# A change to a kernel

A Trainium2 kernel in raw Bass. Each change is traced through the code before it is run; then its result is given, and at the end why.

## The inputs

From the reference program:

~~~python
kernel_name = 'mk_conv_seq_d2_conv_nchw512_r4_d43c47'
~~~

The reference program's inputs, by name, type and shape:

~~~text
x: float32 [2, 128, 56, 56]
L0_conv_w_qs: float32 [128, 128]
L0_conv_b_qs: float32 [128]
L0_conv_w_vs: float32 [128, 128]
L0_conv_b_vs: float32 [128]
L0_conv_mix_w: float32 [2, 16]
L0_conv_w_out: float32 [128, 128]
L0_conv_bn_gamma: float32 [128]
L0_conv_bn_beta: float32 [128]
L1_conv_gamma: float32 [1, 128, 1, 1]
L1_conv_w_qkv: float32 [384, 128]
L1_conv_w_out: float32 [128, 128]
L1_conv_cpb_w0: float32 [32, 2]
L1_conv_cpb_b0: float32 [32]
L1_conv_cpb_w1: float32 [32, 32]
L1_conv_cpb_b1: float32 [32]
L1_conv_cpb_w2: float32 [8, 32]
L1_conv_cpb_b2: float32 [8]
~~~

## The kernel

This version passes the check below. Parts that the changes do not touch are left out, as marked.

~~~python
import numpy as np
import concourse.bass as bass
from concourse import mybir
from contextlib import ExitStack
F32, F16, BF16 = mybir.dt.float32, mybir.dt.float16, mybir.dt.bfloat16
ALU, ACT, AX = mybir.AluOpType, mybir.ActivationFunctionType, mybir.AxisListType
NB, C, H, W = 2, 128, 56, 56
N = H * W
HP = H // 2
NP = HP * HP
QB = 8 * W
ROWS8 = H // 8
QT = 2 * W
TILES = QB // QT
QT0 = 128
HD = 16
D = 2 * H - 1
DR = D + 1
TROWS = 4
TC = TROWS * D
ROUNDS = DR // (4 * TROWS)
BROWS = H + 7
MROWS = H + 6
SPLIT = 31
HALF = NP // 2
INV_BN = float(np.float32(1.0) / np.sqrt(np.float32(1.0 + 1e-5)))
LN_EPS = 1e-5
MAXROW = 48
QW, KW, VW, OW, BV, BQ, BK, WG = 0, 256, 512, 576, 704, 768, 770, 772
C_ID, C_SEL, C_FLIP, C_ONE, C_QM, C_KM, C_MEAN, C_EPS, CW = 0, 128, 132, 188, 189, 191, 193, 321, 322
S_W0Y, S_W0X, S_W1, S_W2, S_B0, S_B1, S_B2, S_WQ, S_BQ, S_GBN, S_BETA, S_GLN, SW = (
    0, 128, 256, 384, 512, 513, 514, 515, 643, 644, 645, 646, 647)
B_SUM, B_MEAN, B_LOG, B_TOP, B_EXP, B_DEN, B_GBN, BW = 0, 2, 4, 20, 28, 44, 52, 53
A_Q, A_K, A_QM, A_KM, AW = 0, 2, 4, 6, 8
NET = [(step - depth, depth) for step in range(ROUNDS + 2) for depth in (2, 1, 0) if 0 <= step - depth < ROUNDS]
NET_HIDDEN = [layer for layer in NET if layer[1] < 2]
RING, RING0, PV = 3, 4, 7
PRE, POST = 14, 16
GROUPS0, GROUPS1 = 4, 2
FIRST1 = NB * GROUPS0 * ROWS8
class Unit:
# ... lines 42 to 57 left out
    def queries(self, t):
        return QT0 // 2 if self.u == ROWS8 - 1 and t == 3 else QT0
UNITS = [Unit(i) for i in range(FIRST1 + NB * GROUPS1 * ROWS8)]
BASE = [0]
for unit in UNITS:
    BASE.append(BASE[-1] + unit.tiles)
STEPS = [(unit, kt) for unit in UNITS for kt in range(unit.tiles)]
LAST = len(STEPS)
class Plan:
    def __init__(self):
        self.pairs = {(s, w): [] for s in range(-PRE, LAST + POST) for w in "ab"}
        self.jobs = {(s, w): [] for s in range(-PRE, LAST + POST) for w in "ab"}
        self.deal_pairs()
        self.place_jobs()
        self.number()
    def start(self, i):
        return BASE[i] if i >= 0 else -7
    def window(self, unit):
        first, end = self.start(unit.i - 1) - 1, BASE[unit.i] - 1
        if not unit.biased and 0 < unit.u < ROWS8 - 1:
            return (first, end - 1) if unit.u % 2 else (first - 1, end)
        return first - (not unit.biased and unit.u > 0), end
    def deal_pairs(self):
        for unit in UNITS:
            places = [(s, w) for s in range(*self.window(unit)) for w in "ab"]
            for k, what in enumerate(unit.work):
                self.pairs[places[k * len(places) // len(unit.work)]].append((unit, k, *what))
    def place_jobs(self):
# ... lines 86 to 89 left out
        for unit in UNITS:
# ... lines 91 to 94 left out
            if unit.biased:
                put(BASE[i] - 10 if i > FIRST1 else BASE[i] - 1, "a", "s", i, 0)
                put(BASE[i] - 1, "a", "s", i, 1)
            else:
                put(BASE[i] - 1, "a", "s", i, 0)
            put(BASE[i + 1] + (8 if i >= FIRST1 else 7), "b", "o", i)
        for n in range(len(NET)):
            put(n, "b", "n", n)
        put(2, "a", "x", 0)
        put(4, "a", "x", 1)
        for group in range(1, len(UNITS) // ROWS8):
            first = UNITS[group * ROWS8]
            if not first.biased:
                at = BASE[first.i - 3]
                put(at, "b", "k", group, 0, 0)
                put(at + 2, "b", "k", group, 1, 0)
                put(at + 4, "b", "v", group, 0)
                continue
            before = range(BASE[first.i - 4], BASE[first.i - 2] + UNITS[first.i - 2].tiles - 3)
            todo = [("k", group, n, p) for n in range(7) for p in range(2)] + [("v", group, m) for m in range(4)]
            for k, job in enumerate(todo):
                put(before[k * len(before) // len(todo)], "b", *job)
        for b in range(NB):
            first = FIRST1 + b * GROUPS1 * ROWS8
            steps = range(BASE[first - 6], BASE[first - 4])
            for n in range(7):
                at = steps[2 * n * len(steps) // 14]
                put(at, "b", "m", b, n)
                put(at + 1, "b", "w", b, n)
    def number(self):
        self.ring, self.nth = {}, {}
        self.order, count = [], {}
        for s in range(-PRE, LAST + POST):
            for w in "ab":
                for unit, k, p, t, c in self.pairs[s, w]:
                    for r in range(2):
                        self.add(("c", unit.i, k, r), count)
                for job in self.jobs[s, w]:
                    self.add(job, count)
    def add(self, job, count):
        self.ring[job] = len(self.order)
        kind = "stack" if job[0] in "qk" else job[0]
        self.nth[job] = count.get(kind, 0)
        count[kind] = self.nth[job] + 1
        self.order.append(job)
    def last(self, kind, match):
        return max(self.nth[j] + 1 for j in self.order if j[0] in kind and match(j))
PLAN = Plan()
def bank_of(job):
    return RING0 + PLAN.ring[job] % RING
def build(nc, x, small, mixes, consts, wg0, wg1, out):
    ctx = ExitStack()
    with ctx:
        def sb(name, shape, dt=F32):
            return ctx.enter_context(nc.sbuf_tensor(name, shape, dt))
        def sem(name):
            return ctx.enter_context(nc.semaphore(name))
        src = [sb(f"src{b}", [C, N]) for b in range(NB)]
        xacc = sb("xacc", [C, NB * N])
        cst = sb("cst", [128, CW])
        sml = sb("sml", [128, SW])
        bar = sb("bar", [128, BW])
# ... lines 157 to 183 left out
        P = ctx.enter_context(nc.psum_tensor("P", [128, 8, 512], F32))
# ... lines 185 to 196 left out
        t_hi = nc.dram_tensor("t_hi", (8, DR * D), F16)
        t_lo = nc.dram_tensor("t_lo", (8, DR * D), F16)
        t_bf = nc.dram_tensor("t_bf", (8, DR * D), BF16)
        g_bias = nc.dram_tensor("g_bias", (8, QT, D * W), F16)
        g_max = nc.dram_tensor("g_max", (8, QT, (D - 1) * W), BF16)
        d_den = nc.dram_tensor("d_den", (4, QB), F32)
        d_rden = nc.dram_tensor("d_rden", (4, QB), F32)
# ... lines 204 to 219 left out
        st_made, exp_done, pv_done = sem("st_made"), sem("exp_done"), sem("pv_done")
        sums_made, den_out, den_in, rden_made, rden_out, rden_in = (sem(n) for n in (
            "sums_made", "den_out", "den_in", "rden_made", "rden_out", "rden_in"))
# ... lines 223 to 228 left out
        q_flat = q_stack[:, :, :].rearrange("k a n -> k (a n)")
        mean = cst[:, C_MEAN:C_MEAN + 128]
        IDLE0 = PLAN.last("k", lambda j: j[1] < NB * GROUPS0)
        def key_columns(group, p, n, rows):
            return keys[group % 2][rows, p, n * 512:(n + 1) * 512].rearrange("k (a c) -> k a c", c=64)[:, :, 0:W]
        def stack_source(job):
            if job[0] == "q":
                unit = UNITS[job[1]]
                return src[unit.b][:, unit.u * QB:(unit.u + 1) * QB], job[2], QB
            first = UNITS[job[1] * ROWS8]
            if first.biased:
                return src[first.b][:, job[2] * QB:(job[2] + 1) * QB], job[3], QB
            return pooled[first.b][:, job[2] * HALF:(job[2] + 1) * HALF], 0, HALF
        def group_of(job):
            return UNITS[job[1]].group if job[0] in "qso" else job[1]
        def is_biased(group):
            return group >= NB * GROUPS0
        def loads(group):
            nth = group // 2 + 1
            return 16 * (5 * min(nth, NB * GROUPS0 // 2) + max(0, nth - NB * GROUPS0 // 2))
        def load_group(eng, group):
            k = group % 2
            if is_biased(group):
                eng.dma_start(wg[k][:, :], wg1[(group - NB * GROUPS0) % GROUPS1]).then_inc(wg_loaded[k], 16)
                return
            packed = wg0[group % GROUPS0]
            eng.dma_start(wg[k][:, :], packed).then_inc(wg_loaded[k], 16)
            for s in range(4):
                p, r = s // 2, s % 2
                eng.dma_start(quarter[k][32 * s:32 * s + 24, :], packed[64 * r:64 * r + 24, BQ + p:BK + p + 1])\
                    .then_inc(wg_loaded[k], 16)
        block = ctx.enter_context(nc.Block())
        @block.sync
        def _(sp):
            sp.dma_start(cst[:, :], consts).then_inc(small_loaded, 16)
            sp.dma_start(src[0][:, :], x[0]).then_inc(x_loaded[0], 16)
            sp.dma_start(sml[:, :], small).then_inc(small_loaded, 16)
# ... lines 266 to 291 left out
            def stage_max(i, p):
                unit = UNITS[i]
                rows = g_max[4 * unit.g + 2 * p:4 * unit.g + 2 * p + 2, :, unit.u * QB:unit.u * QB + MROWS * W]
                sp.dma_start(mstage[0:QT, p, :, :], rows.rearrange("s p n -> p s n")).then_inc(mbias_in[p], 16)
            def stage_rows(i, lo, hi, arrived):
                unit = UNITS[i]
                rows = g_bias[4 * unit.g:4 * unit.g + 4, :, unit.u * QB + lo * W:unit.u * QB + hi * W]
                sp.dma_start(bstage[0:QT, :, lo * W:hi * W], rows.rearrange("s p n -> p s n")).then_inc(arrived, 16)
# ... lines 300 to 305 left out
            for i in range(FIRST1 - 1, len(UNITS)):
                k = i - FIRST1
                if i >= FIRST1 and k:
                    sp.wait_ge(lower_free, k)
                    stage_rows(i, 0, SPLIT, lower_in)
                if i + 2 < len(UNITS):
                    sp.wait_ge(neg_made[0], FIRST1 + k + 2)
                    stage_max(i + 2, 0)
                if i >= FIRST1 and i + 1 < len(UNITS):
                    sp.wait_ge(upper_free, k + 1)
                    stage_rows(i + 1, SPLIT, BROWS, upper_in)
                if i + 2 < len(UNITS):
                    sp.wait_ge(neg_made[1], k + 2)
                    stage_max(i + 2, 1)
                if i > FIRST1 and UNITS[i - 1].g == GROUPS1 - 1:
                    unit = UNITS[i - 1]
                    sp.wait_ge(added, i)
# ... lines 323 to 330 left out
        def _(pool):
            G = nc.gpsimd
# ... lines 333 to 339 left out
            G.iota(pos[:, 0, :], pattern=[[1, DR]], base=-(H - 1), channel_multiplier=0,
                   allow_small_or_imprecise_dtypes=True).then_inc(pos_made, 1)
            G.memset(vals0[0], 1.0)
            G.memset(vals0[1], 1.0).then_inc(cleared, 1)
            def scale_weights(group):
                k = group % 2
                pool.wait_ge(wg_loaded[k], loads(group))
                if is_biased(group):
                    qb, kb, n = wg[k][:, BQ:BQ + 2], wg[k][:, BK:BK + 2], 2
                    qm, km, one = (cst[:, c:c + 1] for c in (C_QM + 1, C_KM + 1, C_ONE))
                    G.tensor_scalar(wg[k][:, KW:KW + 256], wg[k][:, KW:KW + 256], HD ** -0.5, None, ALU.mult)
                else:
# ... lines 352 to 360 left out
            def weigh_output(group):
                first = UNITS[group * ROWS8]
                k, at = group % 2, 2 * first.g + first.b
                pool.wait_ge(pi_made, 1)
                G.tensor_scalar(wg[k][:, OW:OW + 128], wg[k][:, OW:OW + 128], pi[:, at:at + 1], None, ALU.mult)\
                    .then_inc(wout_ready, 1)
# ... lines 367 to 414 left out
            for unit in UNITS:
# ... lines 416 to 420 left out
                if i == FIRST1 + 1:
# ... lines 422 to 426 left out
                    pool.wait_ge(cleared, 5)
                if unit.u == 1 and 1 <= unit.group < len(UNITS) // ROWS8 - 1:
                    pool.wait_ge(yproj, unit.group * ROWS8)
                    load_group(pool, unit.group + 1)
# ... lines 431 to 435 left out
        def _(pe):
            mm = nc.tensor.matmul
            def free(job):
                n = PLAN.ring[job] - RING
# ... lines 440 to 459 left out
                elif last[1] == 0:
                    pe.wait_ge(pi_act, 1)
                else:
                    pe.wait_ge(pi_dve, 1)
            def first_pass(unit, k, p, t, c):
                if k == 0:
                    group = unit.group
                    pe.wait_ge(stacked, 1 + max(PLAN.nth["q", unit.i, int(unit.biased)],
                                                PLAN.last("k", lambda j: j[1] == group) - 1))
                elif not unit.biased and (p, t, c) == (1, 3, 0) and unit.u < ROWS8 - 1:
                    pe.wait_ge(stacked, 1 + PLAN.nth["q", unit.i + 1, 0])
                for r in range(2):
                    job = ("c", unit.i, k, r)
                    free(job)
                    if unit.biased:
                        o = P[0:QT, bank_of(job), 0:QB]
                        rows = slice(64 * r, 64 * r + 48)
                        mm(o.rearrange("q (a n) -> q a n", n=W), q_stack[rows, 2 * (unit.i % 2) + p, t * QT:(t + 1) * QT],
                           key_columns(unit.group, p, c, rows), start=True, stop=True).then_inc(scores_made, 1)
                    else:
                        h = 2 * p + r
                        rows = slice(32 * h, 32 * h + 24)
                        at, size = unit.slot * QB + unit.tile0 + t * QT0, unit.queries(t)
                        mm(P[0:size, bank_of(job), 0:HALF], q_flat[rows, at:at + size],
                           keys0[unit.group % 2][rows, c * HALF:(c + 1) * HALF], start=True, stop=True)\
                            .then_inc(scores_made, 1)
            def scores(s, p):
                unit, kt = STEPS[s]
                n = 2 * s + p
                if n >= 2:
                    pe.wait_ge(exp_done, n - 1)
                if kt == 0:
                    pe.wait_ge(shifted, 1 + PLAN.nth["s", unit.i, p if unit.biased else 0])
                for r in range(2):
                    if unit.biased:
                        rows = slice(64 * r, 64 * r + 49)
                        mm(P[:, 2 * p + r, 0:QB], keys[unit.group % 2][rows, p, kt * 128:(kt + 1) * 128],
                           q_two[unit.i % 2][rows, p, :], start=True, stop=False, skip_group_check=True)
                    else:
                        rows = slice(32 * (2 * p + r), 32 * (2 * p + r) + 25)
                        last = mm(P[0:QT, 2 * p + r, 0:QB], keys0[unit.group % 2][rows, kt * QT:(kt + 1) * QT],
                                  q_two[unit.i % 2][rows, 0, :], start=True, stop=True, skip_group_check=True)
                if not unit.biased:
                    last.then_inc(st_made, 1)
            def biases(s, p):
                unit, kt = STEPS[s]
                nth = unit.i - FIRST1 + 1
                if kt == 0 and p == 0:
                    pe.wait_ge(upper_in, 16 * nth)
                if H - 2 - 2 * kt in (SPLIT - 1, SPLIT - 2) and p == 0:
                    pe.wait_ge(lower_in, 16 * nth)
                for r in range(2):
                    for e in range(2):
                        at = (H - 1 - 2 * kt - e) * W
                        last = mm(P[64 * e:64 * e + W, 2 * p + r, 0:QB], flip[:, :],
                                  bstage[0:QT, 2 * p + r, at:at + QB], start=False, stop=True, skip_group_check=True)
                last.then_inc(st_made, 1)
            def values(s):
                unit, kt = STEPS[s]
                pe.wait_ge(exp_done, 2 * s + 2)
                if kt == 0:
                    pe.wait_ge(vals_made, PLAN.last("v", lambda j: j[1] == unit.group))
                    if unit.i:
                        pe.wait_ge(sums_made, unit.i)
                kr = unit.keys
                table = vals[unit.group % 2] if unit.biased else vals0[unit.group % 2]
                for h in range(4):
                    last = mm(P[32 * h:32 * h + HD + 1, PV, 0:QB], table[0:kr, kt, h, :], probs[0:kr, s % 3, h, :],
                              start=kt == 0, stop=kt == unit.tiles - 1, skip_group_check=True)
                    if h == 0 and unit.biased and kt == 16:
                        last.then_inc(upper_free, 1)
                    if h == 0 and unit.biased and kt == unit.tiles - 1:
                        last.then_inc(lower_free, 1)
                last.then_inc(pv_done, 1)
            def project(job):
                tokens, p, width = stack_source(job)
                group = group_of(job)
                first = UNITS[group * ROWS8]
                c = "qk".index(job[0])
                if first.biased:
                    at = (QW, KW)[c] + 128 * p
                    weights = wg[group % 2][:, at:at + 128]
                else:
                    weights = narrow[group % 2][:, c, :, :].rearrange("c s j -> c (s j)")
                pe.wait_ge(wg_ready, group + 1)
                if first.biased:
                    pe.wait_ge(ln_done, ROWS8 * (first.b + 1))
                elif job[0] == "k":
                    pe.wait_ge(pooled_made, first.b + 1)
                else:
                    pe.wait_ge(x_loaded[first.b], 16)
                free(job)
                mm(P[:, bank_of(job), 0:width], weights, tokens, start=True, stop=True)\
                    .then_inc(proj_made, 1)
            def project_values(job):
                _, group, m = job
                first = UNITS[group * ROWS8]
                if first.biased:
                    pe.wait_ge(ln_done, ROWS8 * (first.b + 1))
                else:
                    pe.wait_ge(pooled_made, first.b + 1)
                free(job)
                tokens = src[first.b] if first.biased else pooled[first.b]
                for slot in range(7):
                    for e in range(2 if first.biased else 1):
                        rows = W if first.biased else QT
                        at = (7 * m + slot) * QT + e * W
                        last = mm(P[64 * e:64 * e + rows, bank_of(job), 64 * slot:64 * slot + 64], tokens[:, at:at + rows],
                                  wg[group % 2][:, VW:VW + 64], start=True, stop=True)
                last.then_inc(vproj, 1)
            def turn_maxima(job):
                _, i, p = job
                unit = UNITS[i]
                pe.wait_ge(neg_made[p], 1 + (i - FIRST1 if p else i))
                free(job)
                bank = bank_of(job)
                slot = 2 * (i % 2) + p if unit.biased else unit.slot
                mm(P[:, bank, 0:QB], eye16[:, :], q_stack[:, slot, :], start=True, stop=False, skip_group_check=True)
                if unit.biased:
                    for t in range(TILES):
                        last = mm(P[:, bank, t * QT:(t + 1) * QT], negmax1[:, p, t, :], ident, start=False, stop=True,
                                  skip_group_check=True)
                else:
                    if unit.tile0:
                        mm(P[:, bank, 0:QT0 // 2], negmax0[:, (i - 1) % 2, 3, :], eye16[:, QT0 // 2:QT0], start=False,
                           stop=True, skip_group_check=True)
                    for t in range(unit.wide):
                        size, at = unit.queries(t), unit.tile0 + t * QT0
                        width = min(size, QB - at)
                        last = mm(P[:, bank, at:at + width], negmax0[0:size, i % 2, t, :], eye16[0:size, 0:width],
                                  start=False, stop=True, skip_group_check=True)
                last.then_inc(neg_turned, 1)
            def project_out(job):
                _, j = job
                unit = UNITS[j]
                if not unit.biased:
                    pe.wait_ge(wout_ready, unit.group + 1)
                pe.wait_ge(scaled_made, j + 1)
                free(job)
                mm(P[:, bank_of(job), 0:QB], wg[unit.group % 2][:, OW:OW + 128], scaled[:, :], start=True, stop=True)\
                    .then_inc(yproj, 1)
            def network(job):
                n = job[1]
                r, depth = NET[n]
                o = P[:, bank_of(job), 0:TC]
                if depth:
                    pe.wait_ge(net_dve, NET_HIDDEN.index((r, depth - 1)) + 1)
                    free(job)
                    w = (S_W1, S_W2)[depth - 1]
                    mm(o, sml[:, w:w + 128], lots[:, 2 + depth, 0:TC], start=True, stop=True).then_inc(net_mm, 1)
                else:
                    pe.wait_ge(pos_steps, 4)
                    free(job)
                    o = o.rearrange("h (a c) -> h a c", c=D)
                    rows = posq[:, 4 * r:4 * r + 4].unsqueeze(2).broadcast_to([128, TROWS, D])
                    mm(o, sml[:, S_W0Y:S_W0Y + 128], rows, start=True, stop=False)
                    mm(o, sml[0:1, S_W0X:S_W0X + 128], pos[0:1, 4, 0:D].unsqueeze(1).broadcast_to([1, TROWS, D]),
                       start=False, stop=True).then_inc(net_mm, 1)
            def mixture(job):
                bank = bank_of(job)
                if job[1] == 0:
                    pe.wait_ge(sums_of_x, 2)
                    free(job)
                    mm(P[:, bank, 0:2], sml[:, S_WQ:S_WQ + 128], bar[:, B_SUM:B_SUM + 2], start=True, stop=True)\
                        .then_inc(pi_mm, 1)
                else:
                    pe.wait_ge(mix_loaded, 16)
                    pe.wait_ge(pi_act, 1)
                    free(job)
                    for k in range(8):
                        last = mm(P[:, bank, 2 * k:2 * k + 2], mix[:, 128 * k:128 * k + 128], bar[:, B_MEAN:B_MEAN + 2],
                                  start=True, stop=True)
                    last.then_inc(pi_mm, 1)
            def moment(job):
                kind, b, n = job
                if kind == "m":
                    pe.wait_ge(added, GROUPS0 * ROWS8 * (b + 1))
                    free(job)
                    mm(P[:, bank_of(job), 0:QB], mean, xacc[:, b * N + n * QB:b * N + (n + 1) * QB], start=True, stop=True)\
                        .then_inc(ln_mean, 1)
                else:
                    pe.wait_ge(ln_sq, ROWS8 * b + n + 1)
                    free(job)
                    mm(P[:, bank_of(job), 0:QB], mean, lnt[:, 0, :], start=True, stop=True).then_inc(ln_var, 1)
            def beside(s, w):
                for job in PLAN.jobs[s, w]:
                    if job[0] in "qk":
                        project(job)
                    elif job[0] == "v":
                        project_values(job)
                    elif job[0] == "s":
                        turn_maxima(job)
                    elif job[0] == "o":
                        project_out(job)
                    elif job[0] == "n":
                        network(job)
                    elif job[0] == "x":
                        mixture(job)
                    else:
                        moment(job)
            pe.wait_ge(small_loaded, 32)
            pe.wait_ge(cleared, 1)
            for s in range(-PRE, LAST + POST):
                inside = 0 <= s < LAST
                biased = inside and STEPS[s][0].biased
                for p, w in enumerate("ab"):
                    if biased:
                        for pair in PLAN.pairs[s, w]:
                            first_pass(*pair)
                    if inside:
                        scores(s, p)
                    if biased:
                        biases(s, p)
                    else:
                        for pair in PLAN.pairs[s, w]:
                            first_pass(*pair)
                    beside(s, w)
                if 1 <= s <= LAST:
                    values(s - 1)
        @block.scalar
        def _(act):
            A = nc.scalar.activation
            act.wait_ge(small_loaded, 32)
            def residual(b):
                act.wait_ge(x_loaded[b], 16)
                A(xacc[:, b * N:(b + 1) * N], src[b][:, :], ACT.Identity, bias=sml[:, S_BETA:S_BETA + 1]).then_inc(xacc_made, 1)
            act.wait_ge(pos_steps, 1)
            A(pos[:, 2, :], pos[:, 1, :], ACT.Ln, bias=1.0).then_inc(logs_made, 1)
            def exponentials(s, p):
                unit, kt = STEPS[s]
                kr = unit.keys
                act.wait_ge(st_made, 2 * s + p + 1)
                if p == 0 and s >= 3:
                    act.wait_ge(pv_done, s - 2)
                A(probs[0:kr, s % 3, 2 * p:2 * p + 2, :], P[0:kr, 2 * p:2 * p + 2, 0:QB], ACT.Exp).then_inc(exp_done, 1)
            def high_part(job):
                _, p, width = stack_source(job)
                group, n = group_of(job), PLAN.nth[job]
                k, c = group % 2, "qk".index(job[0])
                act.wait_ge(proj_made, n + 1)
                if n >= 2:
                    act.wait_ge(stacked, n - 1)
                bias = biases[k][:, (A_QM, A_KM)[c] + p:(A_QM, A_KM)[c] + p + 1]
                if is_biased(group):
                    mask = cst[:, (C_QM, C_KM)[c] + 1:(C_QM, C_KM)[c] + 2]
                else:
                    mask = marks[:, 2 * c:2 * c + 1]
                A(high[:, n % 2, 0:width], P[:, bank_of(job), 0:width], ACT.Identity, bias=bias, scale=mask)\
                    .then_inc(high_made, 1)
            def shift(job):
                _, i, p = job
                act.wait_ge(neg_turned, PLAN.nth[job] + 1)
                A(q_two[i % 2][:, p, :], P[:, bank_of(job), 0:QB], ACT.Copy).then_inc(shifted, 1)
            def network(job):
                n = job[1]
                r, depth = NET[n]
                act.wait_ge(net_mm, n + 1)
                if r and depth < 2:
                    act.wait_ge(net_dve, NET_HIDDEN.index((r - 1, depth)) + 1)
                elif r:
                    act.wait_ge(table_made, 3 * r)
                b = (S_B0, S_B1, S_B2)[depth]
                A(lots[:, depth, 0:TC], P[:, bank_of(job), 0:TC], ACT.Identity, bias=sml[:, b:b + 1]).then_inc(net_act, 1)
            def mixture(job):
                if job[1] == 0:
                    act.wait_ge(pi_mm, 1)
                    A(bar[:, B_MEAN:B_MEAN + 2], P[:, bank_of(job), 0:2], ACT.Identity, bias=sml[:, S_BQ:S_BQ + 1],
                      scale=1.0 / N).then_inc(pi_act, 1)
                else:
                    act.wait_ge(pi_dve, 4)
                    A(bar[:, B_EXP:B_EXP + 16], bar[:, B_LOG:B_LOG + 16], ACT.Exp).then_inc(pi_act, 1)
            def moment(job):
                kind, b, n = job
                nth = ROWS8 * b + n
                if kind == "m":
                    act.wait_ge(ln_cent, nth + 1)
                    if nth:
                        act.wait_ge(ln_var, nth)
                    A(lnt[:, 0, :], src[b][:, n * QB:(n + 1) * QB], ACT.Square).then_inc(ln_sq, 1)
                else:
                    act.wait_ge(ln_var, nth + 1)
                    if nth:
                        act.wait_ge(ln_done, nth)
                    A(lnt[:, 1, :], P[:, bank_of(job), 0:QB], ACT.Ln, bias=cst[:, C_EPS:C_EPS + 1]).then_inc(ln_own, 1)
                    act.wait_ge(ln_own, nth + 1)
                    A(lnt[:, 1, :], lnt[:, 1, :], ACT.Exp, scale=-0.5).then_inc(ln_inv, 1)
            def beside(s, w):
                for job in PLAN.jobs[s, w]:
                    if job[0] in "qk":
                        high_part(job)
                    elif job[0] == "s":
                        shift(job)
                    elif job[0] == "n":
                        network(job)
                    elif job[0] == "x":
                        mixture(job)
                    elif job[0] in "mw":
                        moment(job)
            for s in range(-PRE, LAST + POST):
                for p, w in enumerate("ab"):
                    if 0 <= s < LAST:
                        exponentials(s, p)
                    if p == 0 and s - 1 in BASE[1:]:
                        j = BASE.index(s - 1) - 1
                        act.wait_ge(pv_done, s - 1)
                        if j >= 2:
                            act.wait_ge(scaled_made, j - 1)
                        A(sums[j % 2][:, :], P[:, PV, 0:QB], ACT.Copy).then_inc(sums_made, 1)
                    beside(s, w)
                if s in (1, 6):
                    residual(s // 6)
        @block.vector
        def _(dve):
            V = nc.vector
            def pool_source(b):
                img = src[b][:, :].rearrange("c (y x) -> c y x", x=W)
                px = pooled[b].rearrange("c (y x) -> c y x", x=HP)
                own = pool_steps[0]
                dve.wait_ge(x_loaded[b], 16)
                V.tensor_tensor(tall, img[:, :, 0::2], img[:, :, 1::2], ALU.add).then_inc(own, 1)
                dve.wait_ge(own, 1)
                V.tensor_tensor(tall[:, :, 1:HP], tall[:, :, 1:HP], img[:, :, 1:W - 2:2], ALU.add).then_inc(own, 1)
                dve.wait_ge(own, 2)
                V.tensor_tensor(px, tall[:, 0::2, :], tall[:, 1::2, :], ALU.add).then_inc(own, 1)
                dve.wait_ge(own, 3)
                V.tensor_tensor(px[:, 1:HP, :], px[:, 1:HP, :], tall[:, 1:H - 2:2, :], ALU.add).then_inc(own, 1)
                dve.wait_ge(own, 4)
                V.tensor_scalar(pooled[b], pooled[b], 1.0 / 9.0, None, ALU.mult).then_inc(own, 1)
                dve.wait_ge(own, 5)
                V.tensor_scalar(px[:, 0, :], px[:, 0, :], 1.5, None, ALU.mult).then_inc(own, 1)
                dve.wait_ge(own, 6)
                V.tensor_scalar(px[:, :, 0], px[:, :, 0], 1.5, None, ALU.mult).then_inc(pooled_made, 1)
            def first_pass(unit, k, p, t, c):
                if unit.biased and (t, c) == (0, 0):
                    dve.wait_ge(mbias_in[p], 16 * (unit.i - FIRST1 + 1))
                for r in range(2):
                    job = ("c", unit.i, k, r)
                    settle_stacks(PLAN.ring[job] - RING)
                    dve.wait_ge(scores_made, PLAN.nth[job] + 1)
                    if unit.biased:
                        end = (2 * t + H - 1 - 8 * c) * W + W - 1
                        bias = mstage[0:QT, p, r, end:end - QB:-1] if end >= QB else mstage[0:QT, p, r, end::-1]
                        V.tensor_tensor_reduce(out=junk[:, PLAN.nth[job] % 4, :], in0=P[0:QT, bank_of(job), 0:QB], in1=bias, scale=1.0,
                                               scalar=-3.0e38, op0=ALU.add, op1=ALU.max,
                                               accum_out=maxes1[:, p, t, r, c:c + 1]).then_inc(max_done, 1)
                    else:
                        size = unit.queries(t)
                        V.tensor_reduce(out=maxes0[0:size, unit.i % 2, t, 2 * p + r, c:c + 1],
                                        in_=P[0:size, bank_of(job), 0:HALF], op=ALU.max, axis=AX.X).then_inc(max_done, 1)
                if unit.biased and k + 1 in (len(unit.work) // 2, len(unit.work)):
                    dve.wait_ge(max_done, PLAN.nth["c", unit.i, k, 1] + 1)
                    if unit.i > FIRST1:
                        dve.wait_ge(neg_turned, PLAN.nth["s", unit.i - 1, p] + 1)
                    V.tensor_reduce(out=negmax1[:, p, :, 48::64], in_=maxes1[:, p, :, :, :], op=ALU.max, axis=AX.X,
                                    negate=True).then_inc(neg_made[p], 1)
                elif not unit.biased and k + 1 == len(unit.work):
                    dve.wait_ge(max_done, PLAN.nth["c", unit.i, k, 1] + 1)
                    if unit.i:
                        dve.wait_ge(neg_turned, PLAN.nth["s", unit.i - 1, 0] + 1)
                    n = unit.wide
                    V.tensor_reduce(out=negmax0[:, unit.i % 2, 0:n, 24::32], in_=maxes0[:, unit.i % 2, 0:n, :, :],
                                    op=ALU.max, axis=AX.X, negate=True).then_inc(neg_made[0], 1)
            def stack(job):
                _, p, width = stack_source(job)
                group, n = group_of(job), PLAN.nth[job]
                k = group % 2
                bank = P[:, bank_of(job), 0:width]
                rest = high[:, n % 2, 0:width]
                dve.wait_ge(high_made, n + 1)
                if job[0] == "q":
                    unit = UNITS[job[1]]
                    slot = 2 * (unit.i % 2) + p if unit.biased else unit.slot
                    o, bias = q_stack[:, slot, :], biases[k][:, A_Q + p:A_Q + p + 1]
                else:
                    bias = biases[k][:, A_K + p:A_K + p + 1]
                    if is_biased(group):
                        dve.wait_ge(cleared, 3 if k == 0 else 5)
                        o = key_columns(group, p, job[2], slice(0, 128))
                        bank, rest = (a.rearrange("k (a c) -> k a c", c=W) for a in (bank, rest))
                    else:
                        o = keys0[k][:, job[2] * HALF:(job[2] + 1) * HALF]
                V.scalar_tensor_tensor(out=o, in0=bank, scalar=bias, in1=rest, op0=ALU.add, op1=ALU.add)\
                    .then_inc(stacked, 1)
            waiting = []
            def settle_stacks(n):
                while waiting and PLAN.ring[waiting[0]] <= n:
                    job = waiting.pop(0)
                    if job[0] in "qk":
                        stack(job)
                    elif job[0] == "w":
                        normed(job)
                    elif job[0] == "n":
                        network(job)
                    else:
                        mixture_end()
            def place_values(job):
                _, group, m = job
                biased, k = UNITS[group * ROWS8].biased, group % 2
                dve.wait_ge(vproj, PLAN.nth[job] + 1)
                if biased:
                    dve.wait_ge(cleared, 3 if k == 0 else 5)
                for e in range(2 if biased else 1):
                    size = W if biased else QT
                    rows = slice(64 * e, 64 * e + size)
                    table = vals[k] if biased else vals0[k]
                    last = V.tensor_tensor(
                        table[rows, 7 * m:7 * m + 7, :, 0:HD],
                        P[rows, bank_of(job), 0:448].rearrange("k (a s d) -> k a s d", s=4, d=HD),
                        wg[k][rows, BV:BV + 64].rearrange("k (s d) -> k s d", d=HD).unsqueeze(1)
                        .broadcast_to([size, 7, 4, HD]), ALU.add)
                last.then_inc(vals_made, 1)
            def add_up(job):
                _, j = job
                unit = UNITS[j]
                dve.wait_ge(yproj, j + 1)
                if unit.u == 0 and not unit.biased:
                    dve.wait_ge(xacc_made, unit.b + 1)
                at = unit.b * N + unit.u * QB
# ... lines 878 to 899 left out
            def mixture_begin(job):
                dve.wait_ge(pi_mm, 2)
                V.tensor_copy(bar[:, B_LOG:B_LOG + 16], P[:, bank_of(job), 0:16]).then_inc(pi_dve, 1)
                dve.wait_ge(pi_dve, 1)
                V.tensor_tensor(bar[:, B_TOP:B_TOP + 8], bar[:, own], bar[:, partner], ALU.max).then_inc(pi_dve, 1)
                dve.wait_ge(pi_dve, 2)
                V.tensor_tensor(bar[:, own], bar[:, own], bar[:, B_TOP:B_TOP + 8], ALU.subtract).then_inc(pi_dve, 1)
                V.tensor_tensor(bar[:, partner], bar[:, partner], bar[:, B_TOP:B_TOP + 8], ALU.subtract).then_inc(pi_dve, 1)
            def mixture_end():
                dve.wait_ge(pi_act, 2)
                V.tensor_tensor(bar[:, B_DEN:B_DEN + 8], bar[:, B_EXP:B_EXP + 8], bar[:, B_EXP + 8:B_EXP + 16], ALU.add)\
                    .then_inc(pi_dve, 1)
                dve.wait_ge(pi_dve, 5)
                V.reciprocal(bar[:, B_TOP:B_TOP + 8], bar[:, B_DEN:B_DEN + 8]).then_inc(pi_dve, 1)
                dve.wait_ge(pi_dve, 6)
                V.tensor_tensor(pi[:, :], bar[:, B_EXP:B_EXP + 8], bar[:, B_TOP:B_TOP + 8], ALU.mult).then_inc(pi_made, 1)
            def centre(job):
                _, b, n = job
                dve.wait_ge(ln_mean, ROWS8 * b + n + 1)
                V.tensor_tensor(src[b][:, n * QB:(n + 1) * QB], xacc[:, b * N + n * QB:b * N + (n + 1) * QB],
                                P[:, bank_of(job), 0:QB], ALU.subtract).then_inc(ln_cent, 1)
            def normed(job):
                _, b, n = job
                cols = slice(n * QB, (n + 1) * QB)
                dve.wait_ge(ln_inv, ROWS8 * b + n + 1)
                V.scalar_tensor_tensor(out=src[b][:, cols], in0=src[b][:, cols], scalar=sml[:, S_GLN:S_GLN + 1],
                                       in1=lnt[:, 1, :], op0=ALU.mult, op1=ALU.mult).then_inc(ln_done, 1)
            def beside(s, w):
                for job in PLAN.jobs[s, w]:
                    settle_stacks(PLAN.ring[job] - RING)
                    if job[0] in "qkwn":
                        waiting.append(job)
                    elif job[0] == "v":
                        place_values(job)
                    elif job[0] == "o":
                        add_up(job)
                    elif job[0] == "m":
                        centre(job)
                    elif job == ("x", 1):
                        mixture_begin(job)
                        waiting.append(job)
            V.memset(P[:, PV, :], 0.0)
            V.memset(negmax0[:, :, :, :], 0.0)
            V.memset(negmax1[:, :, :, :], 0.0)
            dve.wait_ge(small_loaded, 32)
            V.tensor_copy(flip[:, :], cst[0:QT, C_FLIP:C_FLIP + W])
            V.tensor_copy(eye16[:, :], cst[:, C_ID:C_ID + 128])
            V.tensor_scalar(bar[:, B_GBN:B_GBN + 1], sml[:, S_GBN:S_GBN + 1], INV_BN, None, ALU.mult)
            pool_source(0)
# ... lines 949 to 952 left out
            for s in range(-PRE, LAST + POST):
# ... lines 954 to 963 left out
                if s == -2:
# ... lines 965 to 972 left out
                    last.then_inc(pos_steps, 1)
                for j in (j for j in range(len(UNITS)) if s == BASE[j + 1] + 3):
                    dve.wait_ge(den_in, 16 * (j + 1))
                    V.reciprocal(rden[:, :, :], den[:, :, :]).then_inc(rden_made, 1)
            settle_stacks(len(PLAN.order))
def kernel(**inputs):
# ... lines 979 to 1046 left out
    arrays = {"in_x": a['x'].reshape(NB, C, N), "in_small": small, "in_mixes": mixes.reshape(128, 1024),
              "in_consts": consts, "in_wg0": wg0, "in_wg1": wg1}
    nc = _bacc.Bacc("TRN2", target_bir_lowering=False, num_devices=1)
    args = [nc.dram_tensor(n, v.shape, _mybir.dt.from_np(v.dtype), kind="ExternalInput").ap() for n, v in arrays.items()]
    args.append(nc.dram_tensor("out_0", (NB, C, N), _mybir.dt.float32, kind="ExternalOutput").ap())
# ... lines 1052 to 1055 left out
~~~

## The check

Each version is built for the chip and then run in the instruction-level simulator with its race detector on. The run must end, and the outputs must be finite and agree with the reference within bounds. A version can fail by a data race, a semaphore race, a deadlock, NaN or inf, wrong values, a read of memory that it has not written, or a refusal by the build. The simulator fills memory that was never written with NaN and refuses most reads of bytes that still belong to an earlier tile.

## Change 1, to the kernel above

~~~diff
--- before.py
+++ after.py
@@ -657,6 +657,8 @@
                         mixture(job)
                     else:
                         moment(job)
+            def fill():
+                mm(P[:, PV, QB:QB + 64], mean, cst[:, 0:64], start=False, stop=True, skip_group_check=True)
             pe.wait_ge(small_loaded, 32)
             pe.wait_ge(cleared, 1)
             for s in range(-PRE, LAST + POST):
@@ -673,6 +675,8 @@
                     else:
                         for pair in PLAN.pairs[s, w]:
                             first_pass(*pair)
+                        if inside and s - 1 not in BASE[1:]:
+                            fill()
                     beside(s, w)
                 if 1 <= s <= LAST:
                     values(s - 1)
~~~

### Trace

1. Hunk 1 defines `fill()` on the tensor queue: one matmul with `mean` stationary ([128,128]) and `cst[:, 0:64]` moving, writing `P[:, PV, QB:QB + 64]`, which is bank 7, columns 448 to 511, on 128 partitions, with `start=False`, no increment and no wait. Hunk 2 calls it in the non-biased branch, after the first-pass pairs and before `beside`, for each of "a" and "b", when `inside and s - 1 not in BASE[1:]`.

2. Operands. `mean = cst[:, C_MEAN:C_MEAN + 128]` is defined in `build`, and `moment` already multiplies fp32 by it. K = 128, M = 128, N = 64, fp32. Columns 448..511 are bytes 1792 to 2047, so the output ends exactly at the 2 KiB bank's edge. `cst` arrives by the first DMA, and `pe.wait_ge(small_loaded, 32)` covers both small loads before the loop. The operands are legal and written.

3. Which engines touch bank 7? The printed lines give `V.memset(P[:, PV, :], 0.0)`, the matmuls in `values`, and the scalar copy `A(sums[j % 2][:, :], P[:, PV, 0:QB], ACT.Copy)`. Ring jobs use banks 4 to 6 (`RING0 + PLAN.ring[job] % RING`), and scores use 0 to 3. So there are two foreign accesses to order: the memset and the copy.

4. Is the memset finished before the first fill? The first fill is at s = 0, w = "a", ahead of any `values`. Before it, `scores(0, 0)` runs with kt = 0 and waits for `shifted`. That comes from the scalar engine after `neg_turned`, from a matmul that waited for `neg_made[0]`, which the vector engine increments on a reduction queued long after the memset. The vector queue is strict FIFO by the Trainium skill's TensorE page, and the reduction itself depends on other vector work behind the memset. `values` formerly relied on the same sort of chain through `vals_made`. The fill follows the memset.

5. Can a fill meet the scalar copy in bank 7? Disjoint columns would not help: the Trainium skill's PSUM page says two engines in one bank and quadrant collide even at different addresses. A non-biased unit has 784 / 112 = 7 key tiles. For unit 0, BASE[1] = 7. The copy sits at s = 8 and waits for `pv_done` 7, meaning values 0 to 6; `values(6)` is queued at the end of iteration 7. Fills of iteration 7 (s - 1 = 6, allowed) precede `values(6)` on the queue, and matmuls complete in program order, so `pv_done` 7 covers them.

6. Iteration 8 has s - 1 = 7, which is in `BASE[1:]`, so both fills are skipped. At its end `values(7)` has kt = 0, unit.i = 1 and executes `pe.wait_ge(sums_made, 1)`. Fills of iteration 9 are behind that wait. The copy is bracketed on both sides. For a middle unit j the numbers are the same: copy at BASE[j+1] + 1, skip at that step, wait `sums_made` j + 1.

7. The last trips: at s = BASE[FIRST1] the step is biased and takes the other branch, so no fill runs there; the copy of unit FIRST1 - 1 at the next step meets none either. Steps s < 0 or s >= LAST are stopped by `inside`.

8. Does a fill damage the running sum? It carries `start=False`, so it clears no written-bits; it sets bits only on columns 448 to 511. `values` accumulates in columns 0 to 447 after its own `start=kt == 0`. In the other direction, that start clears the bits of the whole bank in its quadrant, including the fill's columns, so the next fill overwrites there. No line reads those columns; the copy stops at QB.

9. Could the first fill add onto unwritten bytes? The memset covers all 512 columns, so bit set gives 0 plus product, bit clear gives an overwrite. Magnitude: identity columns times the mean matrix, added a dozen or so times between starts; finite.

10. Row tiles: `values` contracts over `kr` rows starting at partition 0, and the fill over 128 from partition 0, so there are no distinct row tiles in the bank. `skip_group_check=True` is on the fill as on `values`, covering the interleaving with an open group.

11. Semaphores: nothing new waits or increments, so counts and cycles stand. `free`, `add_up` and others are partly left out; the printed lines decide.

12. Forecast: the riskiest access is the fill in bank 7 beside the scalar copy of `PV`. It is closed by the `s - 1 not in BASE[1:]` guard together with `pe.wait_ge(sums_made, unit.i)`. A pass is expected.

Verdict before the run: it passes the check (chance of passing: 90 in 100).

### Result

The version passed the check. It also gave the right result on a Trainium2 chip.

## Why change 1 passed

A near version failed with a data race:

~~~text
PsumBankConflict: PSUM bank conflict (core 0): Activation READ(P) and the earlier PE WRITE(P) both use PSUM bank 7, partitions 0-31, and nothing orders them: the earlier instruction is PE instruction #191 and engine Activation is only synchronized with PE instructions through #188.
Prior Instruction I-2146 :  PE Matmult out=[dt.float32@P_set+4032:[[4096, 128], [1, 64]]] in=[dt.float32@cst_set:[[322, 128], [1, 64]], dt.float32@cst_set+193:[[322, 128], [1, 128]]] start_tensor_calc=True stop_tensor_calc=True tile_size=(128, 128) tile_position=(0, 0) 
[cut]
~~~

From that version to this one:

~~~diff
--- before.py
+++ after.py
@@ -659,5 +659,5 @@
                         moment(job)
             def fill():
-                mm(P[:, PV, QB:QB + 64], mean, cst[:, 0:64], start=True, stop=True, skip_group_check=True)
+                mm(P[:, PV, QB:QB + 64], mean, cst[:, 0:64], start=False, stop=True, skip_group_check=True)
             pe.wait_ge(small_loaded, 32)
             pe.wait_ge(cleared, 1)
@@ -676,5 +676,5 @@
                         for pair in PLAN.pairs[s, w]:
                             first_pass(*pair)
-                        if inside:
+                        if inside and s - 1 not in BASE[1:]:
                             fill()
                     beside(s, w)
~~~

The weak point is PSUM bank 7. `fill()` writes columns 448 to 511, and the scalar engine's `A(sums[j % 2][:, :], P[:, PV, 0:QB], ACT.Copy)` reads columns 0 to 447. The PSUM page of the Trainium skill makes this a conflict: two engines in one bank and quadrant collide even at different addresses. Disjoint columns therefore do not protect.

The guard `s - 1 not in BASE[1:]` does. The copy of unit 0 belongs to s = 8 and waits for `pv_done` 7, which `values(6)` posts at the end of iteration 7. The fills of iteration 7 are queued ahead of it, and matmuls complete in program order. Iteration 8 issues no fill. The fills of iteration 9 stand behind `pe.wait_ge(sums_made, unit.i)` in `values(7)`.

The near version's condition was only `if inside:`; its `start=True` also differs but does not bear on this message. Two fills then followed the matmuls covered by `pv_done`, with nothing ordering them against the copy. The message names that pair: a matmul into `P_set+4032` (7 * 512 + 448) and an Activation read, synchronized only through #188 while the fill is #191. That this was the first unit's copy is likely, since no step is printed.

The printed `start=False` leaves the running sum's written-bits alone, by the PSUM page.

The trace in hindsight. Steps 5 and 6 decided it: `pv_done` 7 covers the fills of iteration 7, iteration 8 has none, and `sums_made` 1 holds back those of iteration 9. The near version's message confirms that this guard was needed.

Step 9's "a dozen or so" recounts to 12 between unit starts: six iterations of two fills.

Step 4's order of the memset before the first fill leans on the vector queue's FIFO and a chain partly in left-out lines; the pass settles it in the checker. Step 5's 7 tiles rest on the left-out part of `Unit`, supported by `start` returning -7. Step 9's "identity columns" is read from the name `C_ID`, and step 8's claim that no line reads the columns covers printed lines only.

To carry over. When filler matmuls are added to spare columns of a PSUM bank that another engine reads, check every fill against each read by bank and quadrant: it is ordered if it is queued before the matmul whose semaphore the reader awaits, or after the tensor engine's wait for the reader.
